# A change to a kernel

A Trainium2 kernel in raw Bass. Each change is traced through the code before it is run; then its result is given, and at the end why.

## The inputs

From the reference program:

~~~python
kernel_name = 'mk_prb_d1_jaxref_1024_081cb2'
def setup_inputs(seed: int = 0):
    np.random.seed(seed)
    _w = jnp.asarray
    def _L0_attn_setup():
        import jax, jax.numpy as jnp
        import numpy as np
        import math
        B, T, C = (2, 2048, 1024)
        H = 16
        D = C // H
        def alibi_slopes(n_heads):
            start = 2.0 ** (-2.0 ** (-(math.log2(n_heads) - 3)))
            return jnp.asarray([start * start ** i for i in range(n_heads)], dtype=jnp.float32)
        key = jax.random.key(seed)
        ks = jax.random.split(key, 6)
        x = jax.random.normal(ks[0], (B, T, C), dtype=jnp.float32)
        W_attn = jax.random.normal(ks[1], (C, 3 * C), dtype=jnp.float32) * 0.02
        b_attn = jnp.zeros((3 * C,), dtype=jnp.float32)
        W_proj = jax.random.normal(ks[2], (C, C), dtype=jnp.float32) * 0.02
        b_proj = jnp.zeros((C,), dtype=jnp.float32)
        temperature = jnp.ones((1,), dtype=jnp.float32) * 2.0
        return {'x': x, 'W_attn': W_attn, 'b_attn': b_attn, 'W_proj': W_proj, 'b_proj': b_proj, 'temperature': temperature}
    _L0_attn_in = _L0_attn_setup()
    def _L0_ffn_setup():
        import jax, jax.numpy as jnp
        import numpy as np
        DIM = 1024
        HIDDEN = 3072
        SCALE = 1.0 / 127.0
        def _dequant(w_int, dtype):
            return w_int.astype(dtype) * jnp.asarray(SCALE, dtype)
        key = jax.random.key(seed)
        k_x, k_g, k_u, k_d = jax.random.split(key, 4)
        x = jax.random.normal(k_x, (4, 2048, DIM), dtype=jnp.float32)
        w_gate = jax.random.randint(k_g, (HIDDEN, DIM), -127, 128, dtype=jnp.int32)
        w_up = jax.random.randint(k_u, (HIDDEN, DIM), -127, 128, dtype=jnp.int32)
        w_down = jax.random.randint(k_d, (DIM, HIDDEN), -127, 128, dtype=jnp.int32)
        return {'x': x, 'w_gate': w_gate, 'w_up': w_up, 'w_down': w_down}
    _L0_ffn_in = _L0_ffn_setup()
    _d = {
        "L0_attn_x": _L0_attn_in["x"],
        "L0_attn_W_attn": _L0_attn_in["W_attn"],
        "L0_attn_b_attn": _L0_attn_in["b_attn"],
        "L0_attn_W_proj": _L0_attn_in["W_proj"],
        "L0_attn_b_proj": _L0_attn_in["b_proj"],
        "L0_attn_temperature": _L0_attn_in["temperature"],
        "L0_ffn_w_gate": _L0_ffn_in["w_gate"],
        "L0_ffn_w_up": _L0_ffn_in["w_up"],
        "L0_ffn_w_down": _L0_ffn_in["w_down"],
    }
    _x0 = _d["L0_attn_x"]
    _d["L0_attn_x"] = jax.random.normal(jax.random.fold_in(jax.random.key(seed), 1), (8, 2048, 1024), dtype=_x0.dtype)
    del _x0
    return _d
~~~

## The kernel

This version passes the check below. Parts that the changes do not touch are left out, as marked.

~~~python
import contextlib
import math
import numpy as np
import ml_dtypes
import concourse.bass as bass
import concourse.mybir as mybir
from concourse.bass_utils import run_bass_kernel_spmd
from concourse.alu_op_type import AluOpType
F32 = mybir.dt.float32
BF16 = mybir.dt.bfloat16
I32 = mybir.dt.int32
AF = mybir.ActivationFunctionType
AX = mybir.AxisListType
BF = ml_dtypes.bfloat16
C = 1024
H = 16
HID = 3072
DC = C // 128
HCN = HID // 128
HCP = HCN // 2
NHP = H // 2
KS = 67
KT = 98
VW = 65
NPT = 8
# ... lines 26 to 39 stand in the diff
    for n in range(4 * H):
        b = n % 4
        for i in range(4):
            for c in range(b):
# ... lines 44 to 56 left out
def attention_plan(sg, tg):
# ... lines 58 to 70 left out
    while n_yt < 4 * NHP:
        k = len(steps)
        S, T, A, M = [], None, [], None
# ... lines 74 to 81 left out
        if t < len(tg) and m_at.get(tg[t][0], k) + 2 <= k:
            T = t
# ... lines 84 to 104 left out
        if qk_half:
            M = ("qk", qk, 1)
            qk, qk_half = qk + 1, 0
            misc_free = k + 2
        elif k >= misc_free:
            if todo_m and (scum >= m_from[todo_m[0]][0] or s == len(sg)) and k >= m_from[todo_m[0]][1]:
                n = todo_m.pop(0)
                m_at[n] = k
                M = ("m", n, 0)
                misc_free = k + 2
            elif qk < 8 * (NHP - 1) and scum >= 68 * (qk // 8) + 24 + 5 * (qk % 8):
                M = ("qk", qk, 0)
                qk_half = 1
            elif todo_y and k >= y_at[todo_y[0]]:
                n = todo_y.pop(0)
                M = ("yt", n, 0)
# ... lines 121 to 124 left out
def build_program(T):
    NT = T // 128
    NTB = T // 512
    nc = bass.Bass("TRN2", target_bir_lowering=False)
    def din(name, shape, dt):
# ... lines 130 to 138 stand in the diff
    wg_r = din("wg_r", [HCP, 128, 2048], I32)
    wu_r = din("wu_r", [HCP, 128, 2048], I32)
    wd_r = din("wd_r", [HCP, 128, 2048], I32)
    ident = din("ident", [128, 128], BF16)
# ... lines 143 to 149 stand in the diff
    st = contextlib.ExitStack()
    with st:
        E = st.enter_context
        sem = {s: E(nc.semaphore(s)) for s in SEMS}
        def sb(stack, name, shape, dt):
            return stack.enter_context(nc.sbuf_tensor(name, shape, dt))
# ... lines 156 to 164 stand in the diff
        eps_s = sb(st, "eps_s", [128, 1], F32)
        cvec_s = sb(st, "cvec_s", [128, 1], F32)
        cbq_s = sb(st, "cbq_s", [128, 8], F32)
        nm = [sb(st, f"nm{i}", [128, 4 * KT], BF16) for i in range(2)]
        with contextlib.ExitStack() as s6:
            hb1 = sb(s6, "hb1", [128, HCN * 512], BF16)
        xnT = sb(st, "xnT", [128, DC * T], BF16)
        wgbuf = [sb(st, f"wgbuf{i}", [128, 2048], BF16) for i in range(2)]
        wubuf = [sb(st, f"wubuf{i}", [128, 2048], BF16) for i in range(2)]
        wpj_b = sb(st, "wpj_b", [128, DC * C], BF16)
        with contextlib.ExitStack() as s0:
            xstage = [sb(s0, f"xstage{i}", [128, C], F32) for i in range(4)]
            wv_b = sb(s0, "wv_b", [128, DC * C], BF16)
        YT = sb(st, "YT", [128, NHP * T], BF16)
        with contextlib.ExitStack() as s1:
            Vt = sb(s1, "Vt", [128, NT * H * VW], BF16)
            with contextlib.ExitStack() as s2:
                xn_st = [sb(s2, f"xn_st{i}", [128, C], BF16) for i in range(4)]
                st6 = [sb(s2, f"st6_{i}", [128, 12], F32) for i in range(4)]
# ... lines 184 to 191 stand in the diff
            th_s = [sb(s1, f"th_s{i}", [128, 512], F32) for i in range(2)]
            gh_s = [sb(s1, f"gh_s{i}", [128, 512], BF16) for i in range(2)]
            hst = [sb(s1, f"hst{i}", [128, 512], BF16) for i in range(4)]
            cm = sb(s1, "cm", [128, 32], F32)
# ... lines 196 to 201 left out
            for p in range(2):
                qx.append([sb(s1, f"qx{p}{j}", [128, T], BF16) for j in range(2)])
                kx.append([sb(s1, f"kx{p}{j}", [128, T], BF16) for j in range(2)])
        with contextlib.ExitStack() as s3:
# ... lines 206 to 212 stand in the diff
            ps_t = s4.enter_context(nc.psum_tensor("ps_t", [128, 1024], F32))
            ps_y = s4.enter_context(nc.psum_tensor("ps_y", [128, 512], F32))
            ps_m = s4.enter_context(nc.psum_tensor("ps_m", [128, 512], F32))
            ps_gu = s4.enter_context(nc.psum_tensor("ps_gu", [128, 1024], F32))
        with contextlib.ExitStack() as s5:
            ps_dn = s5.enter_context(nc.psum_tensor("ps_dn", [128, 2048], F32))
        block = E(nc.Block())
        sg = score_groups()
        tg = key_groups()
        steps = attention_plan(sg, tg)
        NU = 4 * H
        S0 = [sum(1 for g in sg if g[0] < n) for n in range(NU + 1)]
# ... lines 225 to 230 stand in the diff
                         and x[3][1] % 8 == 7 and x[3][2]]
        xT3 = xnT.rearrange("p (d t) -> p d t", d=DC)
        m_users = [("a_k", 4)]
        def m_free(n):
# ... lines 235 to 257 left out
        def _(e):
            def shift(p, tc, k_not_q):
                par = p % 2
                if k_not_q:
                    e.wait_ge(sem["a_k"], 4 * p + tc + 1)
                else:
                    e.wait_ge(sem["v_q"], 4 * p + tc + 1)
                for j in range(2):
                    e.dma_start(out=(kx if k_not_q else qx)[par][j][0:64, tc * 512:(tc + 1) * 512],
                                in_=(kst if k_not_q else qst)[64 * j:64 * j + 64, tc * 512:(tc + 1) * 512]
                                ).then_inc(sem[f"l_h{par}{tc}"], 16)
            def pair_slopes(p):
                for j in range(2):
# ... lines 271 to 286 stand in the diff
                shift(0, tc, True)
            for k, (_, t, _, M) in enumerate(steps):
                if M is not None and M[0] == "qk" and M[2]:
                    p, u = M[1] // 8 + 1, M[1] % 8
                    if u == 0:
                        if p >= 2:
                            e.wait_ge(sem["p_t"], pair_done(p - 2))
# ... lines 294 to 297 left out
                if t == pair_done(NHP - 2):
                    e.wait_ge(sem["p_t"], pair_done(NHP - 2))
                    e.wait_ge(sem["p_qk"], 8 * NHP)
                    for tc in range(NTB):
                        e.wait_ge(sem[f"l_h1{tc}"], (96 if tc == 0 else 64) * (NHP // 2))
                    e.wait_ge(sem["s_wd"], 16 * HCP)
                    for j in range(8):
                        e.dma_start(out=wdres[:, j * 2048:(j + 1) * 2048], in_=wd_sc[j, :, :]).then_inc(
                            sem["l_wd"], 16)
            e.wait_ge(sem["p_t"], len(tg))
            for j in range(8, HCP):
                e.dma_start(out=wdres[:, j * 2048:(j + 1) * 2048], in_=wd_sc[j, :, :]).then_inc(
# ... lines 310 to 320 stand in the diff
                e.dma_start(out=hb[tb % 2][:, :], in_=h_sc[tb, :, :]).then_inc(sem[f"l_hb{tb % 2}"], 16)
        @block.gpsimd
        def _(e):
            def cast_qk(p):
                e.dma_start(out=wqk_b[p % 2][:, :], in_=wqk_r[p, :, :]).then_inc(sem[f"l_wq{p % 2}"], 16)
# ... lines 326 to 342 stand in the diff
                    e.memset(kx[q][j][64:96, :], 0.0).then_inc(sem["g_set"], 1)
                    e.wait_ge(sem["g_set"], k + 2)
                    e.memset(kx[q][j][96:98, :], 1.0).then_inc(sem["g_set"], 1)
            e.wait_ge(sem["v_xn"], NT - 4)
# ... lines 347 to 349 left out
            e.dma_start(out=wpj_b[:, :], in_=wproj_r[:, :]).then_inc(sem["l_wp"], 16)
            def silu(f):
                e.wait_ge(sem["a_th"], f + 1)
                e.tensor_scalar(th_s[f % 2][:, :], th_s[f % 2][:, :], 1.0, 1.0, AluOpType.add,
                                AluOpType.mult).then_inc(sem["g_th"], 1)
                e.wait_ge(sem["g_th"], f + 1)
                e.wait_ge(sem["a_g"], f + 1)
                if f >= 2:
                    e.wait_ge(sem["v_h"], f - 1)
                e.tensor_tensor(gs_s[f % 2][:, :], th_s[f % 2][:, :], gh_s[f % 2][:, :],
                                AluOpType.mult).then_inc(sem["g_s"], 1)
            for f in range(NF):
                silu(f)
                if f % 8 == 0 and f:
                    k = f // 8 - 1
                    if k + 2 < HCP:
                        e.wait_ge(sem["p_u"], 8 * (k + 1))
                        cast_gu(k + 2)
                for p in range(2, NHP):
                    if f == qk_free[p - 2]:
                        e.wait_ge(sem["p_qk"], 8 * (p - 1))
# ... lines 371 to 375 left out
                            e.dma_start(out=wd_sc[2 * k + j, :, :], in_=wd_r[2 * k + j, :, :]).then_inc(
                                sem["s_wd"], 16)
            e.wait_ge(sem["p_av"], len(tg))
            for tt in range(2):
# ... lines 380 to 393 stand in the diff
                e.wait_ge(sem["p_qk"], 8 * p + 2 * tc + 1)
                if p:
                    e.wait_ge(sem[f"l_h{(p - 1) % 2}{tc}"], (96 if tc == 0 else 64) * ((p - 1) // 2 + 1))
                e.tensor_scalar(qst[:, tc * 512:(tc + 1) * 512], ps_m[:, :], cvec_s[:, :],
                                cbq_s[:, p:p + 1], AluOpType.mult, AluOpType.add).then_inc(sem["v_q"], 1)
# ... lines 399 to 415 stand in the diff
                    e.wait_ge(sem[f"l_x{b}"], 16 * (i // 4 + 1))
                    for k in range(2):
                        e.bn_stats(st6[b][:, 6 * k:6 * k + 6], xstage[b][:, k * 512:(k + 1) * 512]).then_inc(
                            sem["v_ln"], 1)
                    e.wait_ge(sem["v_ln"], 4 * i + 1 if i else 2)
                    e.bn_aggr(mv[b][:, :], st6[b][:, :]).then_inc(sem["v_ln"], 1)
                if i:
                    b = (i - 1) % 4
                    e.wait_ge(sem["a_sd"], i)
                    e.reciprocal(rs[b][:, :], sd[b][:, :]).then_inc(sem["v_ln"], 1)
                    e.wait_ge(sem["v_ln"], 4 * i + (3 if i < NT else 0))
                    if i > 4:
# ... lines 428 to 447 stand in the diff
            evac_q(0, NTB - 1)
            y_due = []
            n_qk = 4
            for k, (S, _, A, M) in enumerate(steps):
                for n in y_due:
# ... lines 453 to 455 left out
                    e.wait_ge(sem["p_av"], T0[n + 1])
                    e.reciprocal(rc[:, par * 4:par * 4 + 4].unsqueeze(2), y3[:, :, 64:65]).then_inc(
                        sem["v_rc"], 1)
                    e.wait_ge(sem["v_rc"], n + 1)
                    if p and j == 0:
                        e.wait_ge(sem["p_yt"], 4 * (p - 1) + b + 1)
# ... lines 462 to 465 left out
                        AluOpType.mult, AluOpType.mult).then_inc(sem["v_y"], 1)
                y_due = [tg[a][0] for a in A if T0[tg[a][0] + 1] == a + 1]
                for s in S:
# ... lines 469 to 471 left out
                    e.wait_ge(sem["p_s"], s + 1)
                    e.tensor_reduce(cm[:, c0:c0 + 1], ps_s[:, s % 2 * 512:s % 2 * 512 + w], AX.X,
                                    AluOpType.max, negate=True).then_inc(sem["v_mx"], 1)
                    if S0[n + 1] == s + 1:
# ... lines 476 to 479 left out
                        e.wait_ge(sem["v_mx"], s + 1)
                        if n == 0:
                            e.wait_ge(sem["v_t"], 1)
                        if b:
                            e.tensor_reduce(f3, c3[:, :, 0:b + 1], AX.X, AluOpType.min).then_inc(
                                sem["v_mc"], 1)
                            src = f3
                            c += 1
                            e.wait_ge(sem["v_mc"], c)
                        else:
                            src = c3[:, :, 0:1]
                        if n >= 2:
                            e.wait_ge(sem["p_m"], n - 1)
                        e.tensor_copy(n3[:, :, 96:97], src).then_inc(sem["v_mc"], 1)
                        e.wait_ge(sem["v_mc"], c + 1)
                        e.tensor_tensor(n3[:, :, 97:98], src, n3[:, :, 96:97], AluOpType.subtract).then_inc(
                            sem["v_mc"], 1)
                if M is not None and M[0] == "qk" and M[2] and M[1] % 2 == 0:
                    evac_q(M[1] // 8 + 1, M[1] % 8 // 2)
                for f in units_ended(k, 15):
                    gate_times_up(f)
# ... lines 501 to 511 stand in the diff
                                           xres[tt % 2][:, half * 512:(half + 1) * 512],
                                           AluOpType.mult, AluOpType.add).then_inc(sem["v_out"], 1)
        @block.scalar
        def _(e):
            def evac_k(p, tc):
                e.wait_ge(sem["p_qk"], 8 * p + 2 * tc + 2)
                if p:
                    e.wait_ge(sem[f"l_h{(p - 1) % 2}{tc}"], (96 if tc == 0 else 64) * ((p - 1) // 2 + 1))
                e.activation(kst[:, tc * 512:(tc + 1) * 512], (ps_m if p else ps_y)[:, :], AF.Identity,
                             bias=bqk_s[:, 8 + p:9 + p]).then_inc(sem["a_k"], 1)
            def tanh_gate(f):
                e.wait_ge(sem["p_g"], f + 1)
                if f >= 2:
                    e.wait_ge(sem["g_s"], f - 1)
                e.activation(th_s[f % 2][:, :], ps_gu[:, 0:512], AF.Tanh, scale=0.5 / 127.0).then_inc(
# ... lines 527 to 545 stand in the diff
                    k = i - 2
                    e.wait_ge(sem["p_xT"], k + 1)
# ... lines 548 to 564 stand in the diff
            for k, (_, t, _, M) in enumerate(steps):
                if t is not None:
                    n, pieces = tg[t]
                    w = sum(x[3] for x in pieces)
                    e.wait_ge(sem["p_t"], t + 1)
                    if t >= NPT:
                        e.wait_ge(sem["p_av"], t - NPT + 1)
                    e.activation(pt[t % NPT][:, 0:w], ps_t[:, t % 2 * 512:t % 2 * 512 + w], AF.Exp).then_inc(
                        sem["a_e"], 1)
# ... lines 574 to 577 left out
                if M[0] == "m":
                    n = M[1]
                    h, b = n // 4, n % 4
                    e.wait_ge(sem["p_m"], n + 1)
                    e.activation(qx[h // 2 % 2][h % 2][96:98, b * 512:(b + 1) * 512], ps_m[96:98, :],
                                 AF.Copy).then_inc(sem["a_m"], 1)
                elif M[0] == "yt":
# ... lines 585 to 587 left out
                    e.wait_ge(sem["p_yt"], n_yt)
                    e.activation(YT[:, p * T + b * 512:p * T + (b + 1) * 512], ps_m[:, :], AF.Copy).then_inc(
                        sem["a_yt"], 1)
                elif M[2] and M[1] % 2:
# ... lines 592 to 597 stand in the diff
                f0 = (u % 2) * 128
                tc = u // 2
                for dc in dcs:
                    mm = e.matmul(ps[:, :], wqk_b[p % 2][:, f0 + dc * 256:f0 + dc * 256 + 128],
                                  xnT[:, dc * T + tc * 512:dc * T + (tc + 1) * 512],
                                  start=(dc == 0), stop=(dc == DC - 1))
                return mm
# ... lines 605 to 611 stand in the diff
                        e.wait_ge(sem["a_g"], f)
# ... lines 613 to 619 stand in the diff
                    if r == 7:
# ... lines 621 to 629 stand in the diff
                    if i >= 2:
                        e.wait_ge(sem["a_xe"], i - 1)
                    for dc in range(DC):
                        mm = e.matmul((ps_gu if i % 2 else ps_s)[:, dc * 128:dc * 128 + 128],
# ... lines 634 to 671 stand in the diff
                mid = m0 + (FM[k] - m0 + 1) // 2
                if t is not None:
                    n, pieces = tg[t]
                    h, b = n // 4, n % 4
                    q_, k_ = qx[h // 2 % 2][h % 2], kx[h // 2 % 2][h % 2]
                    c0 = t % 2 * 512
                    if t >= 2:
                        e.wait_ge(sem["a_e"], t - 1)
                    if T0[n] == t:
                        e.wait_ge(sem["a_m"], n + 1)
                    for x, (kt, i0, off, w) in enumerate(pieces):
                        last = x == len(pieces) - 1
                        diag = kt >= 4 * b
                        mm = e.matmul(ps_t[:, c0 + off:c0 + off + w], k_[0:KT, kt * 128:(kt + 1) * 128],
                                      q_[0:KT, b * 512 + i0 * 128:(b + 1) * 512],
                                      start=(x == 0), stop=(last and not diag))
                        if diag:
                            mm = e.matmul(ps_t[:, c0 + off:c0 + off + 128], ident_s[:, :], mask_s[:, 128:256],
                                          start=False, stop=last)
                    mm.then_inc(sem["p_t"], 1)
                gate_up(m0, mid)
                for s in S:
# ... lines 694 to 697 left out
                    r0 = s % 2 * 512
                    if s >= 2:
                        e.wait_ge(sem["v_mx"], s - 1)
# ... lines 701 to 703 left out
                    mm = e.matmul(ps_s[:, r0:r0 + w], q_[0:KS, b * 512 + i * 128:b * 512 + (i + 1) * 128],
                                  k_[0:KS, c0:c0 + w], start=True, stop=not diag)
                    if diag:
                        mm = e.matmul(ps_s[:, r0 + w - 128:r0 + w], ident_s[:, :], mask_s[:, 0:128],
                                      start=False, stop=True)
                    mm.then_inc(sem["p_s"], 1)
                gate_up(mid, FM[k])
                for a in A:
                    n, pieces = tg[a]
                    h = n // 4
                    e.wait_ge(sem["a_e"], a + 1)
                    if T0[n] == a and n:
                        e.wait_ge(sem["v_y"], n)
                    for x, (kt, i0, off, w) in enumerate(pieces):
                        for i in range(i0, 4):
                            c0 = off + (i - i0) * 128
                            mm = e.matmul(ps_y[:, i * VW:(i + 1) * VW], pt[a % NPT][:, c0:c0 + 128],
# ... lines 721 to 723 left out
                    mm.then_inc(sem["p_av"], 1)
# ... lines 725 to 728 left out
                if M[0] == "m":
                    n = M[1]
                    e.wait_ge(sem["v_mc"], MC0[n + 1])
                    for i in range(4):
                        mm = e.matmul(ps_m[0:KT, i * 128:(i + 1) * 128], nm[n % 2][:, i * KT:(i + 1) * KT],
                                      ident_s[:, :], start=(i == 0), stop=(i == 3))
                    mm.then_inc(sem["p_m"], 1)
                    n_m += 1
                elif M[0] == "yt":
                    n = M[1]
                    e.wait_ge(sem["v_y"], n + 1)
                    for i in range(4):
                        mm = e.matmul(ps_m[:, i * 128:(i + 1) * 128], ysb[n % 4][:, i * 128:(i + 1) * 128],
                                      ident_s[:, :], start=(i == 0), stop=(i == 3))
                    mm.then_inc(sem["p_yt"], 1)
                    n_m += 1
                elif M[2] == 0:
                    if M[1] % 8 == 0:
                        p = M[1] // 8 + 1
                        e.wait_ge(sem[f"l_wq{p % 2}"], 16 * (p // 2 + 1))
                    q_or_k(M[1] // 8 + 1, M[1] % 8, ps_m, range(0, 4))
                else:
# ... lines 751 to 785 stand in the diff
    start = 2.0 ** (-(2.0 ** -(math.log2(H) - 3)))
    slopes = np.array([start * start ** i for i in range(H)], dtype=np.float32)
    rest = slopes.astype(np.float64)[:, None] * np.arange(T, dtype=np.float64)[None, :]
    parts = []
    for _ in range(3):
        parts.append(rest.astype(np.float32).astype(BF))
        rest = rest - parts[-1].astype(np.float64)
    i = np.arange(128)
    masks = np.zeros((128, 256), dtype=np.float32)
    masks[:, 0:128][i[None, :] > i[:, None]] = -1e38
    masks[:, 128:256][i[:, None] > i[None, :]] = -1e38
    return {
        "ident": np.eye(128, dtype=BF),
# ... lines 799 to 805 stand in the diff
    wgr = np.ascontiguousarray(
        wg.reshape(HCP, 2, 128, DC, 128).transpose(0, 4, 1, 3, 2).reshape(HCP, 128, 2048))
    wur = np.ascontiguousarray(
        wu.reshape(HCP, 2, 128, DC, 128).transpose(0, 4, 1, 3, 2).reshape(HCP, 128, 2048))
    wdr = np.ascontiguousarray(
        wd.T.reshape(HCP, 2, 128, C).transpose(0, 2, 1, 3).reshape(HCP, 128, 2048))
    wqk = W_attn[:, :2 * C].reshape(DC, 128, 2, NHP, 128).transpose(3, 1, 0, 2, 4).reshape(NHP, 128, 2048)
# ... lines 813 to 821 stand in the diff
        "wg_r": wgr,
        "wu_r": wur,
        "wd_r": wdr,
# ... lines 825 to 827 left out
def kernel(L0_attn_x, L0_attn_W_attn, L0_attn_b_attn, L0_attn_W_proj,
           L0_attn_b_proj, L0_attn_temperature, L0_ffn_w_gate, L0_ffn_w_up,
           L0_ffn_w_down):
    T = int(L0_attn_x.shape[1])
    x = np.ascontiguousarray(np.asarray(L0_attn_x, dtype=np.float32))
    W_attn = np.asarray(L0_attn_W_attn, dtype=np.float32)
    b_attn = np.asarray(L0_attn_b_attn, dtype=np.float32)
# ... lines 835 to 845 left out
~~~

## The check

Each version is built for the chip and then run in the instruction-level simulator with its race detector on. The run must end, and the outputs must be finite and agree with the reference within bounds. A version can fail by a data race, a semaphore race, a deadlock, NaN or inf, wrong values, a read of memory that it has not written, or a refusal by the build. The simulator fills memory that was never written with NaN and refuses most reads of bytes that still belong to an earlier tile.

## Change 1, to the kernel above

~~~diff
--- before.py
+++ after.py
@@ -26,14 +26,14 @@
 LEAD = 22.0
 NF_ATT = 88
 SEMS = (
-    "l_const", "l_x0", "l_x1", "l_x2", "l_x3", "l_bv", "l_wv", "l_wq0", "l_wq1",
+    "l_id", "l_const", "l_x0", "l_x1", "l_x2", "l_x3", "l_bv", "l_wv0", "l_wv1", "l_bp", "l_wq0", "l_wq1",
     "l_h00", "l_h01", "l_h02", "l_h03", "l_h10", "l_h11", "l_h12", "l_h13",
     "l_gu0", "l_gu1", "s_wd", "l_wd", "l_wp", "s_h0", "s_h1", "s_h2", "s_h3",
     "l_hb0", "l_hb1", "l_xr0", "l_xr1", "s_out0", "s_out1",
-    "g_set", "g_th", "g_s",
-    "v_t", "v_bp", "v_cbq", "v_ln", "v_xn", "v_q", "v_mx", "v_mc", "v_rc", "v_y", "v_h", "v_out",
-    "a_c", "a_sd", "a_xe", "a_v", "a_k", "a_m", "a_e", "a_yt", "a_th", "a_g",
-    "p_c", "p_xT", "p_v", "p_qk", "p_s", "p_m", "p_t", "p_av", "p_yt", "p_g", "p_u", "p_d",
+    "g_set", "g_th", "g_s", "g_xr",
+    "v_t", "v_cbq", "v_ln", "v_xn", "v_q", "v_mx", "v_mc", "v_rc", "v_y", "v_h", "v_out",
+    "a_c", "a_sd", "a_xe", "a_v", "a_k", "a_m", "a_e", "a_yt", "a_th", "a_g", "a_b",
+    "p_c", "p_xT", "p_v", "p_qk", "p_s", "p_m", "p_t", "p_av", "p_yt", "p_g", "p_u", "p_b", "p_d", "p_dl",
 )
 def score_groups():
     out = []
@@ -130,9 +130,9 @@
         return nc.dram_tensor(name, shape, dt, kind="ExternalInput").ap()
     xin = din("xin", [T, C], F32)
     wqk_r = din("wqk_r", [NHP, 128, 2048], F32)
-    wv_r = din("wv_r", [128, DC * C], F32)
+    wv_r = din("wv_r", [2, 128, DC * 512], F32)
     battn_qk = din("battn_qk", [128, 16], F32)
-    battn_v = din("battn_v", [1, C], F32)
+    battn_v = din("battn_v", [128, DC], F32)
     wproj_r = din("wproj_r", [128, DC * C], F32)
     bproj = din("bproj", [1, C], F32)
     temp = din("temp", [1, 1], F32)
@@ -143,7 +143,6 @@
     masks = din("masks", [128, 256], BF16)
     slopes = din("slopes", [H, 3, T], BF16)
     ones_f = din("ones_f", [1, 128], F32)
-    ones_b = din("ones_b", [33, 128], BF16)
     out_d = nc.dram_tensor("out", [T, C], F32, kind="ExternalOutput").ap()
     h_sc = nc.dram_tensor("h_sc", [NTB, 128, HCN * 512], BF16, kind="Internal").ap()
     wd_sc = nc.dram_tensor("wd_sc", [HCP, 128, 2048], BF16, kind="Internal").ap()
@@ -156,9 +155,8 @@
         ident_s = sb(st, "ident_s", [128, 128], BF16)
         mask_s = sb(st, "mask_s", [128, 256], BF16)
         onesf_s = sb(st, "onesf_s", [1, 128], F32)
-        onesb_s = sb(st, "onesb_s", [33, 128], BF16)
         bqk_s = sb(st, "bqk_s", [128, 16], F32)
-        bpj_b = sb(st, "bpj_b", [33, C], BF16)
+        bv_b = sb(st, "bv_b", [128, DC], BF16)
         temp_s = sb(st, "temp_s", [1, 1], F32)
         t8_s = sb(st, "t8_s", [1, 1], F32)
         c11_s = sb(st, "c11_s", [1, 1], F32)
@@ -184,8 +182,6 @@
                 mv = [sb(s2, f"mv{i}", [128, 2], F32) for i in range(4)]
                 sd = [sb(s2, f"sd{i}", [128, 1], F32) for i in range(4)]
                 rs = [sb(s2, f"rs{i}", [128, 1], F32) for i in range(4)]
-                bv_b = sb(s2, "bv_b", [1, C], BF16)
-                bpj_f = sb(s2, "bpj_f", [1, C], F32)
             pt = [sb(s1, f"pt{i}", [128, 512], BF16) for i in range(NPT)]
             ysb = [sb(s1, f"ysb{i}", [128, 512], BF16) for i in range(4)]
             gs_s = [sb(s1, f"gs_s{i}", [128, 512], BF16) for i in range(2)]
@@ -206,7 +202,9 @@
             hb0 = sb(s3, "hb0", [128, HCN * 512], BF16)
             xres = [sb(s3, f"xres{i}", [128, C], F32) for i in range(2)]
             outsb = [sb(s3, f"outsb{i}", [128, C], F32) for i in range(2)]
-            pad = sb(s3, "pad", [128, (33280 + 24 * 1024 + 192 - 40 * 1024) // 4], F32)
+            bpj_f = sb(s3, "bpj_f", [1, C], F32)
+            bias_b = sb(s3, "bias_b", [128, C], F32)
+            pad = sb(s3, "pad", [128, (33280 + 24 * 1024 + 192 - 48 * 1024) // 4], F32)
             wdres = sb(s3, "wdres", [128, HCP * 2048], BF16)
         with contextlib.ExitStack() as s4:
             ps_s = s4.enter_context(nc.psum_tensor("ps_s", [128, 1024], F32))
@@ -225,6 +223,13 @@
         T0 = [sum(1 for g in tg if g[0] < n) for n in range(NU + 1)]
         MC0 = [sum(3 if m % 4 else 2 for m in range(n)) for n in range(NU + 1)]
         NF = NTB * HCN
+        def gu_of(f):
+            return (f // 4, f % 4) if f < NF_ATT else (f // 8 * 2 + f % 2, f % 8 // 2)
+        v_at = {i: [(i - 1, 0)] for i in range(1, 5)}
+        v_at[4] += [(tt, 1) for tt in range(4)]
+        for i in range(5, NT + 1):
+            v_at[i] = [(i - 1, 0), (i - 1, 1)]
+        V0 = {i: sum(len(v_at[k]) for k in v_at if k < i) for i in range(NT + 3)}
         FM = [NF_ATT * 16 * (k + 1) // len(steps) for k in range(len(steps))]
         hb = [hb0, hb1]
         qk_free = [4] + [FM[k] // 16 + 1 for k, x in enumerate(steps) if x[3] is not None and x[3][0] == "qk"
@@ -271,16 +276,16 @@
                     e.dma_start(out=kx[p % 2][j][64:67, :], in_=slopes[2 * p + j, :, :]).then_inc(
                         sem[f"l_h{p % 2}0"], 16)
             def store_h(f):
-                tb, hc = f % 4, f // 4
+                hc, tb = gu_of(f)
                 e.wait_ge(sem["v_h"], f + 1)
-                e.dma_start(out=h_sc[tb, :, hc * 512:(hc + 1) * 512], in_=hst[tb][:, :]).then_inc(
+                e.dma_start(out=h_sc[tb, :, hc * 512:(hc + 1) * 512], in_=hst[f % 4][:, :]).then_inc(
                     sem[f"s_h{tb}"], 16)
             for i in range(NT):
                 if i >= 4:
                     e.wait_ge(sem["v_xn"], i - 3)
                 e.dma_start(out=xstage[i % 4][:, :], in_=xin[i * 128:(i + 1) * 128, :]).then_inc(
                     sem[f"l_x{i % 4}"], 16)
-            e.wait_ge(sem["g_set"], 14)
+            e.wait_ge(sem["g_set"], 13)
             pair_slopes(0)
             for tc in range(NTB):
                 shift(0, tc, False)
@@ -310,11 +315,14 @@
                     sem["l_wd"], 16)
             for f in range(NF_ATT, NF):
                 store_h(f)
-            for tb in range(NTB):
+                if f == NF_ATT + 1:
+                    e.wait_ge(sem["s_h0"], 16 * HCN)
+                    e.wait_ge(sem["p_av"], len(tg))
+                    e.dma_start(out=hb0[:, :], in_=h_sc[0, :, :]).then_inc(sem["l_hb0"], 16)
+                    e.dma_start(out=bpj_f[:, :], in_=bproj[:, :]).then_inc(sem["l_bp"], 16)
+            for tb in range(1, NTB):
                 e.wait_ge(sem[f"s_h{tb}"], 16 * HCN)
-                if tb == 0:
-                    e.wait_ge(sem["p_av"], len(tg))
-                elif tb == 1:
+                if tb == 1:
                     e.wait_ge(sem["p_u"], NF)
                 else:
                     e.wait_ge(sem["p_d"], 4 * (tb - 1))
@@ -326,17 +334,18 @@
             def cast_gu(j):
                 e.dma_start(out=wgbuf[j % 2][:, :], in_=wg_r[j, :, :]).then_inc(sem[f"l_gu{j % 2}"], 16)
                 e.dma_start(out=wubuf[j % 2][:, :], in_=wu_r[j, :, :]).then_inc(sem[f"l_gu{j % 2}"], 16)
-            e.dma_start(out=bv_b[0:1, :], in_=battn_v[:, :]).then_inc(sem["l_bv"], 16)
-            for d in range(4):
-                e.dma_start(out=wv_b[:, d * 2048:(d + 1) * 2048],
-                            in_=wv_r[:, d * 2048:(d + 1) * 2048]).then_inc(sem["l_wv"], 16)
-            cast_qk(0)
+            e.dma_start(out=bv_b[:, :], in_=battn_v[:, :]).then_inc(sem["l_bv"], 16)
             e.memset(Vt.rearrange("p (g d) -> p g d", d=VW)[:, :, 64:65], 1.0).then_inc(sem["g_set"], 1)
-            e.wait_ge(sem["g_set"], 1)
-            e.memset(bpj_b[:, :], 0.0).then_inc(sem["g_set"], 1)
+            e.wait_ge(sem["l_x0"], 16)
+            e.wait_ge(sem["l_x1"], 16)
+            for half in range(2):
+                e.dma_start(out=wv_b[:, half * 4096:(half + 1) * 4096], in_=wv_r[half, :, :]).then_inc(
+                    sem[f"l_wv{half}"], 16)
+                if half == 0:
+                    cast_qk(0)
             for q in range(2):
                 for j in range(2):
-                    k = 2 + 3 * (2 * q + j)
+                    k = 1 + 3 * (2 * q + j)
                     e.wait_ge(sem["g_set"], k)
                     e.memset(qx[q][j][64:96, :], 1.0).then_inc(sem["g_set"], 1)
                     e.wait_ge(sem["g_set"], k + 1)
@@ -380,14 +389,15 @@
                 e.dma_start(out=xres[tt][:, :], in_=xin[tt * 128:(tt + 1) * 128, :]).then_inc(
                     sem[f"l_xr{tt}"], 16)
             for tt in range(NT):
-                e.wait_ge(sem["v_out"], 2 * tt + 2)
-                e.dma_start(out=out_d[tt * 128:(tt + 1) * 128, :], in_=outsb[tt % 2][:, :]).then_inc(
-                    sem[f"s_out{tt % 2}"], 16)
-                if tt + 2 < NT:
-                    e.dma_start(out=xres[tt % 2][:, :], in_=xin[(tt + 2) * 128:(tt + 3) * 128, :]).then_inc(
+                if tt >= 2:
+                    e.wait_ge(sem["v_out"], 2 * (tt - 1))
+                    e.dma_start(out=xres[tt % 2][:, :], in_=xin[tt * 128:(tt + 1) * 128, :]).then_inc(
                         sem[f"l_xr{tt % 2}"], 16)
-            e.wait_ge(sem["s_out0"], 16 * NT // 2)
-            e.wait_ge(sem["s_out1"], 16 * NT // 2)
+                if tt == 0:
+                    e.wait_ge(sem["a_b"], 2)
+                e.wait_ge(sem[f"l_xr{tt % 2}"], 16 * (tt // 2 + 1))
+                e.tensor_tensor(xres[tt % 2][:, :], xres[tt % 2][:, :], bias_b[:, :], AluOpType.add).then_inc(
+                    sem["g_xr"], 1)
         @block.vector
         def _(e):
             def evac_q(p, tc):
@@ -399,17 +409,15 @@
             def gate_times_up(f):
                 e.wait_ge(sem["g_s"], f + 1)
                 e.wait_ge(sem["p_u"], f + 1)
-                if f >= 4:
+                if f >= NF_ATT + 4:
+                    e.wait_ge(sem[f"s_h{gu_of(f - 4)[1]}"], 16 * HCN)
+                elif f >= 4:
                     e.wait_ge(sem[f"s_h{f % 4}"], 16 * (f // 4))
                 e.scalar_tensor_tensor(hst[f % 4][:, :], ps_gu[:, 512:1024], 1.0 / 127.0, gs_s[f % 2][:, :],
                                        AluOpType.mult, AluOpType.mult).then_inc(sem["v_h"], 1)
             e.memset(eps_s[:, :], 1e-5)
             e.memset(nm[0][:, :], 0.0)
             e.memset(nm[1][:, :], 0.0).then_inc(sem["v_t"], 1)
-            e.wait_ge(sem["l_const"], 16 * 7)
-            e.tensor_scalar(t8_s[0:1, :], temp_s[0:1, :], 8.0, None, AluOpType.mult).then_inc(sem["v_t"], 1)
-            e.wait_ge(sem["v_t"], 2)
-            e.reciprocal(c11_s[0:1, :], t8_s[0:1, :]).then_inc(sem["v_t"], 1)
             for i in range(NT + 1):
                 if i < NT:
                     b = i % 4
@@ -428,20 +436,16 @@
                         e.wait_ge(sem["p_xT"], i - 4)
                     e.tensor_scalar(xn_st[b][:, :], xstage[b][:, :], mv[b][:, 0:1], rs[b][:, :],
                                     AluOpType.subtract, AluOpType.mult).then_inc(sem["v_xn"], 1)
-                if i == 2:
+                if i == 1:
+                    e.wait_ge(sem["l_const"], 16 * 4)
+                    e.tensor_scalar(t8_s[0:1, :], temp_s[0:1, :], 8.0, None, AluOpType.mult).then_inc(
+                        sem["v_t"], 1)
+                    e.wait_ge(sem["v_t"], 2)
+                    e.reciprocal(c11_s[0:1, :], t8_s[0:1, :]).then_inc(sem["v_t"], 1)
+                if i == 5:
                     e.wait_ge(sem["a_c"], 1)
                     e.tensor_scalar(cbq_s[:, :], bqk_s[:, 0:8], cvec_s[:, :], None, AluOpType.mult).then_inc(
                         sem["v_cbq"], 1)
-                    e.wait_ge(sem["g_set"], 2)
-                    e.tensor_scalar(bpj_f[0:1, :], bpj_f[0:1, :], 127.0, None, AluOpType.mult).then_inc(
-                        sem["v_bp"], 1)
-                    e.wait_ge(sem["v_bp"], 1)
-                    e.tensor_copy(bpj_b[0:1, :], bpj_f[0:1, :]).then_inc(sem["v_bp"], 1)
-                    e.wait_ge(sem["v_bp"], 2)
-                    e.tensor_tensor(bpj_f[0:1, :], bpj_f[0:1, :], bpj_b[0:1, :], AluOpType.subtract).then_inc(
-                        sem["v_bp"], 1)
-                    e.wait_ge(sem["v_bp"], 3)
-                    e.tensor_copy(bpj_b[32:33, :], bpj_f[0:1, :]).then_inc(sem["v_bp"], 1)
                     e.wait_ge(sem["v_cbq"], 1)
                 if i >= 6 and i % 4 == 2:
                     evac_q(0, i // 4 - 1)
@@ -501,11 +505,14 @@
             for f in range(NF_ATT, NF):
                 gate_times_up(f)
             for tt in range(NT):
-                e.wait_ge(sem["p_d"], tt + 1)
-                e.wait_ge(sem[f"l_xr{tt % 2}"], 16 * (tt // 2 + 1))
+                e.wait_ge(sem["g_xr"], tt + 1)
                 if tt >= 2:
                     e.wait_ge(sem[f"s_out{tt % 2}"], 16 * (tt // 2))
                 for half in range(2):
+                    if tt == NT - 1 and half == 0:
+                        e.wait_ge(sem["p_dl"], 1)
+                    else:
+                        e.wait_ge(sem["p_d"], tt + 1)
                     bk = (tt % 2) * 2 + half
                     e.scalar_tensor_tensor(outsb[tt % 2][:, half * 512:(half + 1) * 512],
                                            ps_dn[:, bk * 512:(bk + 1) * 512], 1.0 / 127.0,
@@ -527,19 +534,18 @@
                     sem["a_th"], 1)
                 e.activation(gh_s[f % 2][:, :], ps_gu[:, 0:512], AF.Copy, scale=0.5 / 127.0).then_inc(
                     sem["a_g"], 1)
-            for dst, src in ((ident_s[:, :], ident[:, :]), (mask_s[:, :], masks[:, :]),
-                             (onesf_s[:, :], ones_f[:, :]), (onesb_s[:, :], ones_b[:, :]),
-                             (bqk_s[:, :], battn_qk[:, :]), (temp_s[:, :], temp[:, :]),
-                             (bpj_f[:, :], bproj[:, :])):
+            e.dma_start(out=ident_s[:, :], in_=ident[:, :]).then_inc(sem["l_id"], 16)
+            for dst, src in ((onesf_s[:, :], ones_f[:, :]), (temp_s[:, :], temp[:, :]),
+                             (bqk_s[:, :], battn_qk[:, :]), (mask_s[:, :], masks[:, :])):
                 e.dma_start(out=dst, in_=src).then_inc(sem["l_const"], 16)
-            e.wait_ge(sem["l_const"], 16 * 7)
+            e.wait_ge(sem["v_t"], 1)
             V3 = Vt.rearrange("p (g d) -> p g d", d=VW)
             for i in range(NT + 3):
                 if i < NT:
                     b = i % 4
                     e.wait_ge(sem["v_ln"], 4 * i + 2 if i else 3)
                     e.activation(sd[b][:, :], mv[b][:, 1:2], AF.Sqrt, bias=eps_s[:, :]).then_inc(sem["a_sd"], 1)
-                if i == 0:
+                if i == 4:
                     e.wait_ge(sem["p_c"], 1)
                     e.activation(cvec_s[:, :], ps_m[:, 0:1], AF.Copy).then_inc(sem["a_c"], 1)
                 if 2 <= i < NT + 2:
@@ -548,17 +554,17 @@
                     e.activation(xT3[:, :, k * 128:(k + 1) * 128],
                                  (ps_gu if k % 2 else ps_s).rearrange("p (d t) -> p d t", d=DC),
                                  AF.Copy).then_inc(sem["a_xe"], 1)
-                if i >= 3:
-                    tt = i - 3
-                    for half in range(2):
-                        n = 2 * tt + half
-                        e.wait_ge(sem["p_v"], n + 1)
-                        if n == 0:
-                            e.wait_ge(sem["g_set"], 1)
-                        e.activation(V3[:, tt * H + half * 8:tt * H + half * 8 + 8, 0:64],
-                                     ps_t[:, n % 2 * 512:n % 2 * 512 + 512].rearrange("p (g d) -> p g d", d=64),
-                                     AF.Copy).then_inc(sem["a_v"], 1)
-                if i >= 7 and i % 4 == 3:
+                for x, (tt, half) in enumerate(v_at.get(i - 2, [])):
+                    n = V0[i - 2] + x
+                    e.wait_ge(sem["p_v"], n + 1)
+                    if n == 0:
+                        e.wait_ge(sem["g_set"], 1)
+                    e.activation(V3[:, tt * H + half * 8:tt * H + half * 8 + 8, 0:64],
+                                 ps_t[:, n % 2 * 512:n % 2 * 512 + 512].rearrange("p (g d) -> p g d", d=64),
+                                 AF.Copy).then_inc(sem["a_v"], 1)
+                    if i == 6 and x == 0:
+                        evac_k(0, 0)
+                if i >= 11 and i % 4 == 3:
                     evac_k(0, i // 4 - 1)
             evac_k(0, NTB - 1)
             n_yt = 0
@@ -592,6 +598,23 @@
                     evac_k(M[1] // 8 + 1, M[1] % 8 // 2)
             for f in range(NF_ATT, NF):
                 tanh_gate(f)
+            for half in range(2):
+                e.wait_ge(sem["p_b"], half + 1)
+                e.activation(bias_b[:, half * 512:(half + 1) * 512], (ps_m if half else ps_y)[:, :],
+                             AF.Copy).then_inc(sem["a_b"], 1)
+            for tt in range(NT):
+                if tt < NT - 1:
+                    e.wait_ge(sem["v_out"], 2 * tt + 2)
+                    e.dma_start(out=out_d[tt * 128:(tt + 1) * 128, :], in_=outsb[tt % 2][:, :]).then_inc(
+                        sem[f"s_out{tt % 2}"], 16)
+                    continue
+                for half in range(2):
+                    e.wait_ge(sem["v_out"], 2 * tt + half + 1)
+                    e.dma_start(out=out_d[tt * 128:(tt + 1) * 128, half * 512:(half + 1) * 512],
+                                in_=outsb[tt % 2][:, half * 512:(half + 1) * 512]).then_inc(
+                                    sem[f"s_out{tt % 2}"], 16)
+            e.wait_ge(sem["s_out0"], 16 * NT // 2)
+            e.wait_ge(sem["s_out1"], 16 * (NT // 2 + 1))
         @block.tensor
         def _(e):
             def q_or_k(p, u, ps, dcs):
@@ -605,7 +628,8 @@
             def gate_up(m0, m1):
                 for m in range(m0, m1):
                     f, r = divmod(m, 16)
-                    j, tb, dc = f // 8, f % 4, r % 8
+                    j, dc = f // 8, r % 8
+                    hc, tb = gu_of(f)
                     if r == 0 and f % 8 == 0:
                         e.wait_ge(sem[f"l_gu{j % 2}"], 32 * (j // 2 + 1))
                     if r == 0 and f:
@@ -613,7 +637,7 @@
                     if r == 8 and f:
                         e.wait_ge(sem["v_h"], f)
                     w = wubuf[j % 2] if r >= 8 else wgbuf[j % 2]
-                    w0 = f // 4 % 2 * 1024 + dc * 128
+                    w0 = hc % 2 * 1024 + dc * 128
                     mm = e.matmul(ps_gu[:, r // 8 * 512:r // 8 * 512 + 512], w[:, w0:w0 + 128],
                                   xnT[:, dc * T + tb * 512:dc * T + tb * 512 + 512],
                                   start=(dc == 0), stop=(dc == DC - 1))
@@ -621,9 +645,7 @@
                         mm.then_inc(sem["p_g"], 1)
                     if r == 15:
                         mm.then_inc(sem["p_u"], 1)
-            e.wait_ge(sem["l_const"], 16 * 7)
-            e.wait_ge(sem["v_t"], 3)
-            e.matmul(ps_m[:, 0:1], onesf_s[0:1, :], c11_s[0:1, :], start=True, stop=True).then_inc(sem["p_c"], 1)
+            e.wait_ge(sem["l_id"], 16)
             for i in range(NT + 2):
                 if i < NT:
                     e.wait_ge(sem["v_xn"], i + 1)
@@ -634,38 +656,41 @@
                                       xn_st[i % 4][:, dc * 128:(dc + 1) * 128], ident_s[:, :],
                                       start=(dc % 4 == 0), stop=(dc % 4 == 3))
                     mm.then_inc(sem["p_xT"], 1)
-                if 1 <= i <= NT:
-                    tt = i - 1
+                if i == 3:
+                    e.wait_ge(sem["v_t"], 3)
+                    e.wait_ge(sem["l_const"], 16 * 4)
+                    e.matmul(ps_m[:, 0:1], onesf_s[0:1, :], c11_s[0:1, :], start=True, stop=True).then_inc(
+                        sem["p_c"], 1)
+                for x, (tt, half) in enumerate(v_at.get(i, [])):
+                    n = V0[i] + x
                     e.wait_ge(sem["a_xe"], tt + 1)
                     if i == 1:
-                        e.wait_ge(sem["l_wv"], 64)
-                        e.wait_ge(sem["l_bv"], 16)
-                    for half in range(2):
-                        n = 2 * tt + half
-                        if n >= 2:
-                            e.wait_ge(sem["a_v"], n - 1)
-                        for dc in range(DC):
-                            e.matmul(ps_t[:, n % 2 * 512:n % 2 * 512 + 512],
-                                     xnT[:, dc * T + tt * 128:dc * T + (tt + 1) * 128],
-                                     wv_b[:, dc * C + half * 512:dc * C + half * 512 + 512],
-                                     start=(dc == 0), stop=False)
-                        e.matmul(ps_t[:, n % 2 * 512:n % 2 * 512 + 512], onesb_s[0:1, :],
-                                 bv_b[0:1, half * 512:half * 512 + 512], start=False, stop=True).then_inc(
-                                     sem["p_v"], 1)
-                if i >= 5 and i % 4 == 1:
-                    tc = i // 4 - 1
-                    if tc == 0:
+                        e.wait_ge(sem["l_wv0"], 16)
+                    if i == 4 and x == 1:
+                        e.wait_ge(sem["a_xe"], 4)
                         e.wait_ge(sem["l_wq0"], 16)
                         e.wait_ge(sem["a_c"], 1)
-                    else:
-                        e.wait_ge(sem["v_q"], tc)
-                        e.wait_ge(sem["a_k"], tc)
+                        q_or_k(0, 0, ps_m, range(DC)).then_inc(sem["p_qk"], 1)
+                        q_or_k(0, 1, ps_y, range(DC)).then_inc(sem["p_qk"], 1)
+                        e.wait_ge(sem["l_wv1"], 16)
+                    if n >= 2:
+                        e.wait_ge(sem["a_v"], n - 1)
+                    for dc in range(DC):
+                        mm = e.matmul(ps_t[:, n % 2 * 512:n % 2 * 512 + 512],
+                                      xnT[:, dc * T + tt * 128:dc * T + (tt + 1) * 128],
+                                      wv_b[:, half * 4096 + dc * 512:half * 4096 + dc * 512 + 512],
+                                      start=(dc == 0), stop=(dc == DC - 1))
+                    mm.then_inc(sem["p_v"], 1)
+                if i >= 9 and i % 4 == 1:
+                    tc = i // 4 - 1
+                    e.wait_ge(sem["v_q"], tc)
+                    e.wait_ge(sem["a_k"], tc)
                     q_or_k(0, 2 * tc, ps_m, range(DC)).then_inc(sem["p_qk"], 1)
                     q_or_k(0, 2 * tc + 1, ps_y, range(DC)).then_inc(sem["p_qk"], 1)
             e.wait_ge(sem["v_q"], NTB)
             e.wait_ge(sem["a_k"], NTB)
             e.wait_ge(sem["a_v"], 2 * NT)
-            e.wait_ge(sem["g_set"], 14)
+            e.wait_ge(sem["g_set"], 13)
             n_m = 0
             for k, (S, t, A, M) in enumerate(steps):
                 m0 = FM[k - 1] if k else 0
@@ -751,35 +776,52 @@
                     q_or_k(M[1] // 8 + 1, M[1] % 8, ps_m, range(4, 8)).then_inc(sem["p_qk"], 1)
                     n_m += 1
             gate_up(NF_ATT * 16, NF * 16)
+            e.wait_ge(sem["a_yt"], 4 * NHP)
+            e.wait_ge(sem["l_wp"], 16)
+            e.wait_ge(sem["l_bv"], 16)
+            e.wait_ge(sem["l_bp"], 16)
+            for half in range(2):
+                ps = ps_m if half else ps_y
+                for cc in range(DC):
+                    e.matmul(ps[:, :], bv_b[:, cc:cc + 1].broadcast_to([128, 128]),
+                             wpj_b[:, cc * C + half * 512:cc * C + half * 512 + 512], start=(cc == 0),
+                             stop=False)
+                e.matmul(ps[:, :], onesf_s[0:1, :], bpj_f[0:1, half * 512:half * 512 + 512], start=False,
+                         stop=True).then_inc(sem["p_b"], 1)
             e.wait_ge(sem["v_mx"], len(sg))
             e.wait_ge(sem["a_e"], len(tg))
-            e.wait_ge(sem["a_yt"], 4 * NHP)
-            e.wait_ge(sem["l_wp"], 16)
-            e.wait_ge(sem["v_bp"], 4)
+            def out_part(tt, kind, half, last):
+                tb, ts = divmod(tt, 4)
+                r0 = tt % 2 * 1024 + half * 512
+                if kind < DC:
+                    return e.matmul(ps_dn[:, r0:r0 + 512],
+                                    YT[:, kind * T + tt * 128:kind * T + (tt + 1) * 128],
+                                    wpj_b[:, kind * C + half * 512:kind * C + half * 512 + 512],
+                                    start=(kind == 0), stop=False)
+                hc = kind - DC
+                return e.matmul(ps_dn[:, r0:r0 + 512],
+                                hb[tb % 2][:, hc * 512 + ts * 128:hc * 512 + ts * 128 + 128],
+                                wdres[:, hc * 1024 + half * 512:hc * 1024 + half * 512 + 512],
+                                start=False, stop=last)
             for tt in range(NT):
                 tb, ts = divmod(tt, 4)
-                r0 = tt % 2 * 1024
                 if tt >= 2:
                     e.wait_ge(sem["v_out"], 2 * (tt - 1))
-                for cc in range(DC):
+                if tt == NT - 1:
+                    for kind in range(DC + HCN):
+                        mm = out_part(tt, kind, 0, kind == DC + HCN - 1)
+                    mm.then_inc(sem["p_dl"], 1)
+                    for kind in range(DC + HCN):
+                        mm = out_part(tt, kind, 1, kind == DC + HCN - 1)
+                    mm.then_inc(sem["p_d"], 1)
+                    continue
+                for kind in range(DC + HCN):
+                    if kind == DC and tt == 0:
+                        e.wait_ge(sem["l_wd"], 16 * HCP)
+                    if kind == DC and ts == 0:
+                        e.wait_ge(sem[f"l_hb{tb % 2}"], 16 * (tb // 2 + 1))
                     for half in range(2):
-                        e.matmul(ps_dn[:, r0 + half * 512:r0 + half * 512 + 512],
-                                 YT[:, cc * T + tt * 128:cc * T + (tt + 1) * 128],
-                                 wpj_b[:, cc * C + half * 512:cc * C + half * 512 + 512],
-                                 start=(cc == 0), stop=False)
-                for half in range(2):
-                    e.matmul(ps_dn[:, r0 + half * 512:r0 + half * 512 + 512], onesb_s[:, :],
-                             bpj_b[:, half * 512:half * 512 + 512], start=False, stop=False)
-                if tt == 0:
-                    e.wait_ge(sem["l_wd"], 16 * HCP)
-                if ts == 0:
-                    e.wait_ge(sem[f"l_hb{tb % 2}"], 16 * (tb // 2 + 1))
-                for hc in range(HCN):
-                    for half in range(2):
-                        mm = e.matmul(ps_dn[:, r0 + half * 512:r0 + half * 512 + 512],
-                                      hb[tb % 2][:, hc * 512 + ts * 128:hc * 512 + ts * 128 + 128],
-                                      wdres[:, hc * 1024 + half * 512:hc * 1024 + half * 512 + 512],
-                                      start=False, stop=(hc == HCN - 1))
+                        mm = out_part(tt, kind, half, kind == DC + HCN - 1)
                 mm.then_inc(sem["p_d"], 1)
     return nc
 def _consts(T):
@@ -799,7 +841,6 @@
         "masks": masks.astype(BF),
         "slopes": np.ascontiguousarray(np.stack(parts, axis=1)),
         "ones_f": np.ones((1, 128), dtype=np.float32),
-        "ones_b": np.ones((33, 128), dtype=BF),
     }
 def make_inputs(xb, W_attn, b_attn, W_proj, b_proj, temperature, wg, wu, wd, T):
     con = _consts(T)
@@ -813,9 +854,10 @@
     d = {
         "xin": np.ascontiguousarray(xb),
         "wqk_r": np.ascontiguousarray(wqk),
-        "wv_r": np.ascontiguousarray(W_attn[:, 2 * C:].reshape(DC, 128, C).transpose(1, 0, 2).reshape(128, DC * C)),
+        "wv_r": np.ascontiguousarray(
+            W_attn[:, 2 * C:].reshape(DC, 128, 2, 512).transpose(2, 1, 0, 3).reshape(2, 128, DC * 512)),
         "battn_qk": np.ascontiguousarray(b_attn[:2048].reshape(16, 128).T),
-        "battn_v": np.ascontiguousarray(b_attn[2048:].reshape(1, C)),
+        "battn_v": np.ascontiguousarray(b_attn[2048:].reshape(DC, 128).T),
         "wproj_r": np.ascontiguousarray(W_proj.reshape(DC, 128, C).transpose(1, 0, 2).reshape(128, DC * C)),
         "bproj": np.ascontiguousarray(b_proj.reshape(1, C)),
         "temp": np.ascontiguousarray(temperature.reshape(1, 1)),
~~~

### Trace

**1. Hunks, in order.**
- SEMS: adds `l_id`, `l_wv0/1`, `l_bp`, `g_xr`, `a_b`, `p_b`, `p_dl`; drops `l_wv`, `v_bp`.
- Inputs: `wv_r` is split in halves, `battn_v` becomes [128, 8], `ones_b` goes.
- SBUF: `bv_b` becomes persistent, `bpj_b` and `onesb_s` go. `bpj_f` and `bias_b` join `s3`, and `pad` shrinks by 8 KiB.
- `gu_of`, `v_at`, `V0` are new schedules.
- Sync: `store_h` is remapped, `hb0` is loaded early after f=89, and `bpj_f` is loaded with it.
- GpSimd: weight DMA order, `g_set` total of 13, and a residual-plus-bias add.
- Vector: new `hst` waits, moved constants, and a `g_xr`/`p_dl` tail.
- Scalar: new V evacuations, `bias_b` copies, output DMAs.
- Tensor: V and QK order, bias matmuls on `ps_y`/`ps_m`, `out_part`.
- Host: layouts of `wv_r` and `battn_v`.

**2. `gu_of`.** f=0 gives (0,0) and f=87 gives (21,3). f=88..95 give (22,0),(23,0),(22,1),(23,1),(22,2),(23,2),(22,3),(23,3). All 96 pairs occur once. The weight block is j=f//8=11 for hc 22 and 23, and `w0 = hc % 2 * 1024` agrees.

**3. Is `hst[f%4]` free?** f=91 waits `s_h3` for 16*22, which covers store 87. f=92 and 93 wait `s_h0` for 384, covering stores 88 and 89. f=94 and 95 wait `s_h1` for 384, covering 90 and 91. No later store can supply those counts, because each needs a larger `v_h`.

**4. V schedule, can it lock?** `v_at[4]` holds (3,0),(0,1),(1,1),(2,1),(3,1) with V0[4]=3.
- PE at i=3 waits `v_t` 3, which Vector supplies at i=1, then raises `p_c`. Scalar takes `p_c` at i=4, before it evacuates tile 2; PE has issued it without needing that evacuation.
- PE at i=4, x=1 waits `a_xe` 4 (Scalar i=5) and `a_c`, then issues both QK products. Its n=5 waits `a_v` 4, given at Scalar i=6, x=0. Scalar then does `evac_k(0, 0)`, whose `p_qk` 2 was issued before n=4. No cycle.
- Middle, i=9: `v_q` 1 comes at Vector i=6 and `a_k` 1 at Scalar i=6. Scalar i=11 and Vector i=10 evacuate tc=1.
- Last: Scalar i=18 takes `v_at[16]`, giving 32 V evacuations, as `a_v` 2*NT asks.

**5. Constants.** `l_const` has four DMAs and its waits ask 64. Scalar no longer waits for it, yet reads `bqk_s` in `evac_k`. The `p_qk` wait carries PE's earlier `l_const` wait, so the write is ordered. `g_set`: 1 + 12 = 13, and the chain k=1,4,7,10 matches.

**6. Bias arithmetic and operands.** `bv_b[p, cc]` is b[128cc+p] and `wpj_b` row p block cc is W_proj[128cc+p]. The broadcast stationary therefore puts b_v·W_proj on every row, and the fp32 ones product adds b_proj. Softmax weights sum to one, so moving the V bias past attention is exact algebra. The old code scaled its bias by 127 and divided later; the new bias joins `xres`, which is not divided. Each output is one bank of 512 columns. PE waits `a_yt` 32 before touching `ps_m`, and the last `yt` already waited for `v_y` on `ps_y`. `ps_dn` takes banks 0 to 3, so it avoids banks 4 and 5.

**7. What did the new `s3` names land on?** `s1` and `s3` start at the same base.

In `s1`:
- `Vt` 0..33280
- `pt` ..41472
- `ysb` ..45568
- `gs_s[0]` ..46592, `gs_s[1]` ..47616
- `th_s` ..51712, `gh_s` ..53760, `hst` ..57856

The last plus 192 is 58048, the figure in the `pad` formula.

In `s3`:
- `hb0` 0..24576
- `xres` ..32768
- `outsb` ..40960
- `bpj_f` ..45056
- `bias_b` ..49152
- `pad` of 8896 bytes to 58048, so `wdres` does not move.

**8. `bpj_f` over `pt[7]` and `ysb`.** Its DMA follows `s_h0` 384, hence `v_h` 90, hence `p_u` 90. PE raises that after the whole steps loop, so the `ysb` transposes are complete. `p_av` at `len(tg)` covers `pt`. This overlay is sound, as is `hb0` over `Vt`.

**9. `bias_b` over `gs_s` and `th_s[0]`.** Columns 0..511 are bytes 45056..47104, which include `gs_s[0]` and the first 512 bytes of `gs_s[1]`. Columns 512..1023 are 47104..49152, with the rest of `gs_s[1]` and 1536 bytes of `th_s[0]`. The last users:
- `silu(95)` on GpSimd writes `gs_s[1]` and raises `g_s` to 96.
- `gate_times_up(95)` on Vector reads `gs_s[1]` after `g_s` 96 and `p_u` 96, then raises `v_h` to 96.
- `silu(94)` on GpSimd uses `th_s[0]` and writes `gs_s[0]`, which `gate_times_up(94)` on Vector then reads before it raises `v_h` to 95.

What orders Scalar's copy after them? Scalar has run `tanh_gate(95)`, which waits `g_s` 94 and `p_g` 96, then waits `p_b` 1. PE raises `p_b` after `gate_up`; its strongest Vector wait is `e.wait_ge(sem["v_h"], f)` at f=95, that is 95. That closes f=94: `gs_s[0]` and `th_s[0]` are free.

For f=95 the remaining waits before `p_b` are `a_yt`, `l_wp`, `l_bv` and `l_bp`. The last carries only `v_h` 90 and `p_av`. None carries `g_s` 96 or `v_h` 96. So Scalar's write to 46592..47104 is unordered with both GpSimd's write and Vector's read of `gs_s[1]`. The nine bias matmuls merely take time, which probably puts the copy later in practice, but engines have separate streams and only semaphores order them.

**10. Tail.** `xres` refills wait `v_out` 2*(tt-1), and the add waits its load and `a_b` 2. For tile 15, `p_dl` releases bank 2 while PE fills bank 3, and half 1 waits `p_d` 16. `s_out1` gets 7 + 2 DMAs = 144, equal to 16*(NT//2+1). `hb1` over `xnT` still waits `p_u` NF.

**11. Weighing.** Schedules, counts, arithmetic and PSUM use hold. The one fault is the missing order between `bias_b` and the last `gs_s[1]` accesses, present on every schedule as an absent edge. Values would likely stay right in simulated time, so a detector that goes by order should report it. The forecast is a data race in SBUF.

Verdict before the run: it fails with a data race (chance of passing: 14 in 100).

### Result

The version failed with a data race.

~~~text
RaceCondition: Single-core race (core 0)
WRITE(bias_b) without proper synchronization with prior op READ(gs_s1) which is DVE instruction #1158, but this WRITE is only synchronized with DVE instructions through #1157.
Prior Instruction I-3864 : DVE TensorScalarPtr out=[dt.bfloat16@hst3_set:[[512, 128], [1, 512]]] in=[dt.float32@ps_gu_set+512:[[1024, 128], [1, 512]], 0.007874015748031496, dt.bfloat16@gs_s1_set:[[512, 128], [1, 512]]] op0=AluOpType.mult reverse0=False op1=AluOpType.mult reverse1=False apply_transpose=False is_tensor_scalar_addr=False is_scalar_tensor_tensor=True is_tensor_tensor_scan=False negate_second_output=False  update:S[v_h]++1
Current Instruction I-6485 : ACT Activation out=[dt.float32@bias_b_set:[[1024, 128], [1, 512]]] in=[dt.float32@ps_y_set:[[512, 128], [1, 512]], 0, 1, 0] func=ActivationFunctionType.Copy  update:S[a_b]++1
~~~

## Trying a fix

Step 9 of the trace found this fault. DVE #1158, with `update:S[v_h]++1` and `gs_s1`, is `gate_times_up(95)`; I-6485 is Scalar's first `bias_b` copy, ordered only through #1157. Scalar needs `v_h` at `NF`, which also carries `g_s` 96.

~~~diff
--- before.py
+++ after.py
@@ -599,4 +599,5 @@
             for f in range(NF_ATT, NF):
                 tanh_gate(f)
+            e.wait_ge(sem["v_h"], NF)
             for half in range(2):
                 e.wait_ge(sem["p_b"], half + 1)
~~~

`v_h` reaches `NF` only after Vector reads `gs_s[1]` for f=95, itself after `g_s` 96, so both halves of `bias_b` follow every `gs_s` and `th_s[0]` use. Vector needs nothing from Scalar's copies before that count, so no cycle arises. 96 is the final count, and no space changes. The remaining risk is a second fault in the output tail that this race hid; its counts and buffer reuse trace cleanly. Chance of passing: 88 in 100.

The patched version passed the check.

The pass confirms that the added order removes the reported race and that no further fault shows in the simulator; the patched version was not run on a chip. The patch cures the fault. Both halves of `bias_b` overlap `gs_s[1]`, so the wait orders no more than needed. It gives up only the overlap of the copies with the last `gate_times_up`. The same wait on PE before its first `p_b` increment would also do, but would hold back bias matmuls.

## Why change 1 failed

The rule, from the Trainium skill's architecture overview, is that engines run in parallel and synchronise only through semaphores. Before the change `pad` covered these bytes and nothing wrote it, so the last gate needed no order against a later write. A chip has no such order either, so `hst[3]` could be corrupted. The nine bias matmuls before the first `p_b` increment take time but order nothing.

The trace in hindsight. Step 9 decided it: it laid out the bytes, found PE's last Vector wait to be 95 and named the pair that the message reports. Recounted and right: `pad` 8896 bytes, `wdres` still at 58048, `g_set` 13, 32 V evacuations, `s_out1` 144. Step 8 calls the `bpj_f` overlay sound, and the patched version passed with no wait added there. The pass also agrees with the trace's clearing of the new V schedule, the `hst` waits and the tail, in the simulator only. No second fault was named.

To carry over. When a new buffer takes over padding in an overlaid SBUF region, list by bytes the old buffers beneath it, and check that each write to the new buffer is ordered, directly or through a chain of waits, after the last read and the last write of each old one. A chain that carries a count one short of the last access does not give that order.
